# A change to a kernel

A Trainium2 kernel in raw Bass. Each change is traced through the code before it is run; then its result is given, and at the end why.

## The inputs

From the reference program:

~~~python
kernel_name = 'mk_flamingo_gated_d1_seqx_r8_08fc00'
~~~

The reference program's inputs, by name, type and shape:

~~~text
x: float32 [64, 128, 128]
ctx_768: float32 [64, 77, 96]
g_xattn: float32 [1]
g_ffn: float32 [1]
L0_xattn_Wq: float32 [128, 128]
L0_xattn_bq: float32 [128]
L0_xattn_Wk: float32 [96, 128]
L0_xattn_bk: float32 [128]
L0_xattn_Wv: float32 [96, 128]
L0_xattn_bv: float32 [128]
L0_xattn_Wo: float32 [128, 128]
L0_xattn_bo: float32 [128]
L0_ffn_router_w: float32 [32, 128]
L0_ffn_router_bias: float32 [32]
L0_ffn_gate_w: float32 [32, 128, 128]
L0_ffn_up_w: float32 [32, 128, 128]
L0_ffn_down_w: float32 [32, 128, 128]
L0_ffn_sgate_w: float32 [512, 128]
L0_ffn_sup_w: float32 [512, 128]
L0_ffn_sdown_w: float32 [128, 512]
~~~

## The kernel

This version passes the check below. Parts that the changes do not touch are left out, as marked.

~~~python
from contextlib import ExitStack
import concourse.bass as bass
from concourse import mybir
F32 = mybir.dt.float32
BF16 = mybir.dt.bfloat16
U32 = mybir.dt.uint32
I32 = mybir.dt.int32
ALU = mybir.AluOpType
ACT = mybir.ActivationFunctionType
AX_X = mybir.AxisListType.X
B, T, D = 64, 128, 128
NKV, CKV = 77, 96
NH = 16
HD = D // NH
CLAMP = 10000.0
EPS = 1e-5
E, H = 32, 128
TOPK = 4
HS = 512
NS = HS // 128
TOKENS = B * T
CHUNKS = B // 4
EARLY = 2
MID = 8
ROW = D + 2
STRIDE = TOKENS + 128
DUMMY = E * STRIDE
XROWS = DUMMY + 128
TILES = 288
U3 = 18
X_PARTS = (2, 14, 16, 32)
TG = TILES // U3
EAT = 20
TW = EAT + U3 + 2
EHALF = 12
PER = 2
UNIT_AT = (6, 14)
PADS_SP = 16
NOWHERE = 1 << 20
C_ID, C_TRI, C_ONE, C_IOTA, C_EOFF, C_T, C_DEST, C_STEP, C_PADD, C_P, C_MASK, C_IND, C_TIND, C_END = (
    0, 128, 256, 384, 416, 448, 468, 472, 476, 477, 478, 482, 490, 498)
W_Q, W_O, W_R, W_SG, W_SU, W_SD, W_END = 0, 128, 256, 288, 800, 1312, 1824
V_RB, V_BO, V_BQ, V_GX, V_GF, V_END = 0, 32, 160, 161, 162, 163
GH = 4
NG = NH // GH
GK = GH * NKV
CH = GK // 128
TAIL = GK - 128 * CH
FILLS = NG * CH // 4 + 1
GC = GH * HD + GH
GS = 4 * GC
def build(nc, x, ctxT, wkv, wts, vecs, consts, gu, dn, out):
    x_rows = nc.dram_tensor("x_rows", (XROWS, ROW), F32).ap()
    y_rows = nc.dram_tensor("y_rows", (TOKENS * TOPK, D), F32).ap()
    tab_dram = nc.dram_tensor("tab_dram", (TG, TW), I32).ap()
    with ExitStack() as stack:
        def sb(name, shape, dt=F32):
            return stack.enter_context(nc.sbuf_tensor(name, shape, dt))
        def sem(name):
            return stack.enter_context(nc.semaphore(name))
        def sems(name, n=2):
            return [sem(f"{name}{i}") for i in range(n)]
        cst = sb("cst", [128, C_END])
        w = sb("w", [128, W_END])
        vec = sb("vec", [128, V_END])
        wkv_sb = sb("wkv_sb", [CKV + 1, 2 * D])
        w_gu = sb("w_gu", [128, E * 2 * H])
        w_dn = sb("w_dn", [128, E * D])
        x_all = sb("x_all", [128, B * D])
        x2T_all = sb("x2T_all", [128, TOKENS])
# ... lines 71 to 78 left out
        ident = cst[:, C_ID:C_ID + 128]
# ... lines 80 to 135 left out
        tab_sb = sb("tab_sb", [1, TG * TW], I32)
        pad = sb("pad", [128, ROW])
        xin = sb("xin", [128, U3, ROW])
        xT = sb("xT", [128, 2, 128])
        sg = sb("sg", [128, 2, H])
        h = sb("h", [128, 2, H])
        hT = sb("hT", [128, 2, 128])
        y_sb = sb("y_sb", [128, U3, D])
        ssg = sb("ssg", [128, 2, 512])
        hs = sb("hs", [128, 2, 512])
        yld = w_gu[:, 0:16 * TOPK * D].rearrange("p (s q k d) -> p s q k d", s=4, q=4, k=TOPK)
        ps = stack.enter_context(nc.psum_tensor("ps", [128, 8, 512], F32))
        bank = [ps[:, i, :] for i in range(8)]
        ps_p, ps_o, ps_f, ps_b = bank[4:8]
        ps_xT, ps_gu, ps_hT, ps_dn, ps_g, ps_u, ps_y = bank[0], bank[1:3], bank[3], bank[4], bank[5], bank[6], bank[7]
        ov = ps[:, 5:7, :].rearrange("p b n -> p (b n)")[:, 0:NG * GS].rearrange("p (g c) -> p g c", c=GS)
        s_cst, s_w, s_vec, s_wkv, s_moe = sem("s_cst"), sem("s_w"), sem("s_vec"), sem("s_wkv"), sem("s_moe")
        s_x = sems("s_x", 4)
# ... lines 154 to 160 left out
        S = {n: sem(n) for n in names.split()}
# ... lines 162 to 165 left out
        t_step, t_tab, t_store, t_load, t_padded, t_padded2, t_basei = (sem(n) for n in (
            "t_step", "t_tab", "t_store", "t_load", "t_padded", "t_padded2", "t_basei"))
        xin_in, y_sent = sems("xin_in", U3), sems("y_sent", U3)
        xT_p, xT_d, gu_p, sg_d, h_d, hT_p, hT_d, dn_p, y_d = (sems(n, PER) for n in (
            "xT_p", "xT_d", "gu_p", "sg_d", "h_d", "hT_p", "hT_d", "dn_p", "y_d"))
        yld_in, out_sent = sems("yld_in", 4), sems("out_sent")
        sg_p, ssg_d, hs_d, sy_p, take_d, acc_d = (sem(n) for n in ("sg_p", "ssg_d", "hs_d", "sy_p", "take_d", "acc_d"))
        def need(eng, s, count):
            if not isinstance(count, int) or count > 0:
                eng.wait_ge(s, count)
        passed = sem("passed")
        half_d = sem("half_d")
        def need_first(eng, s, count):
            need(eng, s, count)
            if not isinstance(count, int):
                eng.sem_inc(passed, 1)
        def pipeline(eng, step):
            for i in range(-2, 4):
                step(i, i % 2, lambda k, i=i: 0 <= i + k < B)
            with eng.Fori(1, B // 4 - 1) as j:
                for u in range(4):
                    step(4 * j + u, u % 2, lambda k: True)
            for i in range(B - 4, B + 3):
                step(i, i % 2, lambda k, i=i: 0 <= i + k < B)
        def upto(m, u, each, slots=2):
            return each * ((m - u) // slots) if isinstance(m, int) else each // slots * (m - u)
        def counts(eng, j, last=0, dma=False):
            per_body, each = (1, 16) if dma else (U3 // PER, 1)
            return [None] * dma + [each * (per_body * j + k) if isinstance(j, int) else eng.to_reg(each * (per_body * j + k))
                    for k in range(0 if dma else -1, last + 1)]
        def tile_done(eng, places, n, u):
            need(eng, places[u % len(places)], n[u // len(places) + 2])
        def after(ins, places, n, u):
            count = n[u // len(places) + 2]
            return ins._wait_ge(places[u % len(places)], count)
        def bodies(body, fori):
            body(0, 0, 0, first=True)
            body(1, 0, 1)
            with fori(1, MID - 1) as c:
                body(2 * c, c, 0)
                body(2 * c + 1, c, 1)
            body(TG - 2, MID - 1, 0)
            body(TG - 1, MID - 1, 1, last=True)
        def numbers(eng, numbers_sb, at, n, top):
            return nc.values_load_multi_w_load_instructions(
                numbers_sb[0:1, bass.ds(at, n)], engines=[eng.engine], min_val=0, max_val=top,
                skip_runtime_bounds_check_because="the table is computed within its bounds")[1]
        block = stack.enter_context(nc.Block())
        @block.sync
        def _(sp):
            xv = x.rearrange("b t d -> t b d")
            def load_x(q):
                first, n = sum(X_PARTS[:q]), X_PARTS[q]
                sp.dma_start(x_all[:, first * D:(first + n) * D].rearrange("p (b d) -> p b d", d=D),
                             xv[:, first:first + n, :]).then_inc(s_x[q], 16)
            def load_ctx(m, u):
                sp.dma_start(ctx_sb[:, u, :], ctxT[:, bass.ds(m * NKV, NKV)]).then_inc(ctx_in[u], 16)
            load_x(0)
            sp.dma_start(vec[:, :], vecs).then_inc(s_vec, 16)
# ... lines 225 to 232 left out
            half = E * H
            later = {0: lambda: load_x(2),
                     1: lambda: load_x(3),
                     2: lambda: sp.dma_start(w_gu[:, 0:half], gu[:, 0:half]).then_inc(s_moe, 16),
                     3: lambda: sp.dma_start(w_gu[:, half:], gu[:, half:]).then_inc(s_moe, 16),
                     B - 4: lambda: sp.dma_start(w[:, W_SG:], wts[:, W_SG:]).then_inc(s_moe, 16),
                     B - 3: lambda: sp.dma_start(w_dn[:, :], dn).then_inc(s_moe, 16)}
            def step(i, u, has):
                if has(2) and not (isinstance(i, int) and i < 0):
                    need(sp, kv_p, i + 1)
                    load_ctx(i + 2, u)
                if isinstance(i, int) and i in later:
                    later[i]()
            pipeline(sp, step)
            sp.wait_ge(t_basei, 1)
            def paddings(e):
                for first in numbers(sp, basei, 4 * e, 4, XROWS - 128):
                    sp.dma_start(x_rows[bass.ds(first, 128), :], pad[:, :]).then_inc(t_padded, 16)
            with sp.Fori(0, 2) as e:
                paddings(e)
            sp.wait_ge(t_tab, 2)
            sp.dma_start(tab_dram, tab[0:TG, :]).then_inc(t_store, 16)
            with sp.Fori(2, PADS_SP // 4) as e:
                paddings(e)
            sp.wait_ge(t_store, 16)
            sp.dma_start(tab_sb[:, :], tab_dram.rearrange("(o n) k -> o (n k)", o=1)).then_inc(t_load, 16)
            sp.wait_ge(t_load, 16)
            sp.wait_ge(t_padded, 16 * (PADS_SP + 1))
            sp.wait_ge(t_padded2, 16 * (E - PADS_SP))
            for u in range(2):
                sp.wait_ge(sent[u], 64 * (B // 2))
            def load_tiles(j):
                firsts = numbers(sp, tab_sb, j * TW, U3, XROWS - 128)
                for u in range(U3):
                    need(sp, y_sent[u], 16 * j)
                    sp.dma_start(xin[:, u, :], x_rows[bass.ds(firsts[u], 128), :]).then_inc(xin_in[u], 16)
            load_tiles(0)
            with sp.Fori(1, TG) as j:
                load_tiles(j)
            for u in range(U3):
                sp.wait_ge(y_sent[u], 16 * TG)
            yv = y_rows.rearrange("(t p k) d -> p t (k d)", p=T, k=TOPK)
            outv = out.rearrange("b t d -> t b d")
            def load_y(c, v):
                if c >= 4:
                    sp.wait_ge(acc_d, c - 3)
                sp.dma_start(yld[:, v, :, :, :].rearrange("p q k d -> p q (k d)"),
                             yv[:, 4 * c:4 * c + 4, :]).then_inc(yld_in[v], 16)
            def store(c, v):
                sp.wait_ge(acc_d, c + 1)
                sp.dma_start(outv[:, 4 * c:4 * c + 4, :],
                             x_all[:, 4 * c * D:4 * (c + 1) * D].rearrange("p (q d) -> p q d", d=D)).then_inc(
                                 out_sent[v], 16)
# ... lines 286 to 291 left out
            for v in range(2):
                sp.wait_ge(out_sent[v], 16 * (CHUNKS // 2))
        @block.gpsimd
        def _(pool):
            pool.wait_ge(s_cst, 16)
            nc.gpsimd.tensor_copy(dest[:, 1, :], cst[:, C_DEST:C_DEST + TOPK]).then_inc(s_dest0, 1)
            nc.gpsimd.memset(pad[:, :], 0.0).then_inc(s_pad, 1)
            pool.wait_ge(s_pad, 1)
            nc.gpsimd.tensor_copy(pad[:, D:D + 1].bitcast(U32), cst[:, C_PADD:C_PADD + 1]).then_inc(s_pad, 2)
            pool.wait_ge(s_b2g, 1)
            pool.wait_ge(s_dest0, 1)
            def step(i, u, has):
                o = 1 - u
                if isinstance(i, int) and i in (-2, 0, 3):
                    for q in {-2: (0,), 0: (1,), 3: (2, 3)}[i]:
                        pool.wait_ge(s_x[q], 16)
                if has(0):
                    need_first(pool, xn_d, i + 1)
                    xi = x_all[:, bass.ds(i * D, D)]
                    nc.gpsimd.tensor_tensor(xi, xi, bias2[:, :], ALU.add).then_inc(xb_d, 1)
                if has(2):
                    m = i + 2
                    need(pool, rs1_d, m + 1)
                    need(pool, xnT_p, m - 1)
                    need_first(pool, xn_d, m)
                    nc.gpsimd.tensor_tensor(xc[:, :], x_all[:, bass.ds(m * D, D)],
                                            mv1[:, u, 0:1].broadcast_to([128, D]), ALU.subtract).then_inc(xc_d, 1)
                    need(pool, xc_d, m + 1)
                    nc.gpsimd.tensor_tensor(xn[:, u, :], xc[:, :], rs1[:, u:u + 1].broadcast_to([128, D]),
                                            ALU.mult).then_inc(xn_d, 1)
                if has(-3):
                    m, v = i - 3, o
                    need(pool, pos_d, m + 1)
                    nc.gpsimd.tensor_tensor(prod[:, :, :], onehot[:, :, :],
                                            pos[:, :].unsqueeze(1).broadcast_to([128, TOPK, E]),
                                            ALU.mult).then_inc(prod_d, 1)
                    need(pool, sent[v], upto(m, v, 64))
                    need_first(pool, dest_d, m)
                    nc.gpsimd.tensor_copy(payload[:, v, :, D:D + 1].rearrange("p k o -> p (k o)").bitcast(U32),
                                          dest[:, 1 - v, :]).then_inc(pidx_d, 1)
                    need(pool, pidx_d, m + 1)
                    nc.gpsimd.tensor_tensor(dest[:, v, :], dest[:, 1 - v, :], cst[:, C_STEP:C_STEP + TOPK],
                                            ALU.add).then_inc(dest_d, 1)
                    need_first(pool, slot_d, m + 1)
                    for k in range(TOPK):
                        nc.gpsimd.indirect_dma_start(
                            x_rows, bass.IndirectOffsetOnAxis(ap=slot[:, v, k:k + 1], axis=0),
                            payload[:, v, k, :], None).then_inc(sent[v], 16)
            pipeline(pool, step)
            def scatter(n, u):
                if u % 2 == 0:
                    need_first(pool, y_d[(u + 1) % PER], n[(u + 1) // PER + 2])
                nc.gpsimd.indirect_dma_start(
                    y_rows, bass.IndirectOffsetOnAxis(ap=xin[:, u, D:D + 1].bitcast(U32), axis=0), y_sb[:, u, :], None,
                    bounds_check=TOKENS * TOPK - 1, oob_is_err=False).then_inc(y_sent[u], 16)
            with pool.Fori(0, TG) as j:
                n = counts(pool, j, U3 // PER)
                for u in range(U3):
                    scatter(n, u)
        @block.scalar
        def _(act):
# ... lines 353 to 359 left out
            def step(i, u, has):
                o = 1 - u
                def relu(n):
                    p = prob[:, u, 2 * n:2 * n + 2, 0:128 * CH]
                    need(act, diff_d, 2 * i + n + 1)
                    nc.scalar.activation(p, p, ACT.Relu, scale=-1.0).then_inc(relu_d, 1)
                def relu_tails():
                    need(act, diff_d, 2 * i)
                    need(act, pt_p, FILLS * (i - 1))
                    nc.scalar.activation(ptail[:, o, :, 0:TAIL], prob[:, o, :, 128 * CH:GK], ACT.Relu,
                                         scale=-1.0).then_inc(relu_d, 1)
                def fill(f):
                    n = 4 if f < FILLS - 1 else NG // 2
                    need(act, pt_p, FILLS * (i - 1) + f + 1)
                    need(act, pv_p, FILLS * (i - 2) + f + 1)
                    nc.scalar.activation(pT[:, f, 0:n, :].rearrange("p a b -> p (a b)"), ps_p[:, 0:n * T], ACT.Exp,
                                         scale=-1.0).then_inc(pt_d, 1)
# ... lines 377 to 431 left out
                if has(-2):
                    need(act, x2T_p, i - 1)
                    need(act, lg_p, i - 2)
                    nc.scalar.copy(x2T[:, :], ps_b[:, 0:T]).then_inc(x2T_d, 1)
                    nc.scalar.copy(x2T_all[:, bass.ds((i - 2) * T, T)], ps_b[:, 0:T]).then_inc(x2Ta_d, 1)
            pipeline(act, step)
            nc.scalar.preload_act_table(ACT.Silu)
            def ssilu(n, u):
                need(act, sg_p, 2 * n + 1)
                need(act, hs_d, n - 1)
                nc.scalar.activation(ssg[:, u % 2, :], bank[u % 2][:, :], ACT.Silu).then_inc(ssg_d, 1)
            act.wait_ge(t_basei, 1)
            for n in range(4 * EARLY):
                if n % 2 == 0:
                    firsts = numbers(act, basei, PADS_SP + 2 * n, 4, XROWS - 128)
                for first in firsts[2 * (n % 2):2 * (n % 2) + 2]:
                    act.dma_start(x_rows[bass.ds(first, 128), :], pad[:, :]).then_inc(t_padded2, 16)
                ssilu(n, n % 4)
            def evac(n, u):
                tile_done(act, xT_p, n, u)
                nc.scalar.copy(xT[:, u % 2, :], ps_xT[:, 0:128]).then_inc(xT_d[u % PER], 1)
            def silu(n, u):
                tile_done(act, gu_p, n, u)
                nc.scalar.activation(sg[:, u % 2, :], ps_gu[u % 2][:, 0:H], ACT.Silu).then_inc(sg_d[u % PER], 1)
            def h_turned(n, u):
                tile_done(act, hT_p, n, u)
                nc.scalar.copy(hT[:, u % 2, :], ps_hT[:, 0:128]).then_inc(hT_d[u % PER], 1)
            def mixed_silu(j, k):
                unit = 4 * (EARLY + j) + k
                need(act, sg_p, 2 * unit + 1)
                need(act, hs_d, unit - 1)
                nc.scalar.activation(ssg[:, k % 2, :], ps_g[:, :], ACT.Silu).then_inc(ssg_d, 1)
            def body(j, c, half, first=False, last=False):
                n = counts(act, j, U3 // PER + 1)
                for u in range(U3):
                    silu(n, u)
                    if not (first and u == 0):
                        h_turned(n, u - 1)
                    if not (last and u >= U3 - 2):
                        evac(n, u + 2)
                    if u in UNIT_AT:
                        mixed_silu(c, 2 * half + UNIT_AT.index(u))
            for u in range(2):
                evac(counts(act, 0, 1), u)
            bodies(body, act.Fori)
            h_turned(counts(act, TG - 1, U3 // PER), U3 - 1)
            with act.Fori(EARLY + MID, CHUNKS) as j:
                for u in range(4):
                    ssilu(4 * j + u, u)
        @block.vector
        def _(dve):
            nc.vector.memset(ptail[:, :, :, :], 0.0).then_inc(s_zero, 1)
# ... lines 484 to 500 left out
            dve.wait_ge(s_tg, 1)
            nc.vector.tensor_scalar(bias2[:, :], vec[:, V_BO:V_BO + D], tg[:, 0:1], None, ALU.mult).then_inc(s_b2g, 1)
            dve.wait_ge(s_base0, 1)
            mask = cst[:, C_MASK:C_MASK + GH].unsqueeze(1).unsqueeze(3).broadcast_to([128, 2, GH, NKV])
            def step(i, u, has):
# ... lines 506 to 514 left out
                if has(2):
                    m = i + 2
                    nc.vector.bn_stats(st1[:, u, :], x_all[:, bass.ds(m * D, D)]).then_inc(st1_d, 1)
                if has(-2):
                    need(dve, rden_d, i - 1)
# ... lines 520 to 529 left out
                def maxima(n):
                    need(dve, s_p, 2 * i + n + 1)
                    nc.vector.reduce_max(mx[:, 2 * GH * n:2 * GH * (n + 1)].rearrange("p (g a) -> p g a", a=GH),
                                         ps[:, 2 * n:2 * n + 2, 0:GK].rearrange("p g (a k) -> p g a k", k=NKV),
                                         AX_X).then_inc(mx_d, 1)
# ... lines 535 to 571 left out
                def difference(n):
                    nc.vector.scalar_tensor_tensor(
                        out=prob[:, u, 2 * n:2 * n + 2, :].rearrange("p g (a k) -> p g a k", a=GH),
                        in0=ps[:, 2 * n:2 * n + 2, 0:GK].rearrange("p g (a k) -> p g a k", k=NKV), scalar=-CLAMP,
                        in1=mxc[:, 2 * GH * n:2 * GH * (n + 1)].rearrange("p (g a) -> p g a", a=GH).unsqueeze(
                            3).broadcast_to([128, 2, GH, NKV]),
                        op0=ALU.max, op1=ALU.subtract).then_inc(diff_d, 1)
# ... lines 579 to 621 left out
            def shared_hidden(n, u):
                need(dve, ssg_d, n + 1)
                need(dve, sg_p, 2 * n + 2)
                need(dve, sy_p, 4 * (n - 1))
                nc.vector.tensor_tensor(hs[:, u % 2, :], ssg[:, u % 2, :], bank[2 + u % 2][:, :],
                                        ALU.mult).then_inc(hs_d, 1)
            def take(c):
                for q in range(4):
                    xq = x_all[:, bass.ds((4 * c + q) * D, D)]
                    need(dve, sy_p, 16 * c + 12 + q + 1)
                    nc.vector.scalar_tensor_tensor(out=xq, in0=bank[4 + q][:, 0:D], scalar=tg[:, 1:2], in1=xq,
                                                   op0=ALU.mult, op1=ALU.add).then_inc(take_d, 1)
            steps = [0]
            def link(ins):
                steps[0] += 1
                ins.then_inc(t_step, 1)
                dve.wait_ge(t_step, steps[0])
# ... lines 639 to 655 left out
            link(nc.vector.reduce_sum(et[:, :], past[:, :, :], AX_X))
            nc.vector.tensor_scalar(tab[:, EAT:TW], et[:, :], float(E - 1), None, ALU.min).then_inc(t_tab, 1)
            shared_hidden(0, 0)
            half = [128, U3, E]
# ... lines 660 to 673 left out
            take(EARLY - 1)
            def hidden(n, u):
                tile_done(dve, sg_d, n, u)
                nc.vector.tensor_tensor(h[:, u % 2, :], sg[:, u % 2, :], ps_gu[u % 2][:, H:2 * H],
                                        ALU.mult).then_inc(h_d[u % PER], 1)
            def result(n, u):
                tile_done(dve, dn_p, n, u)
                nc.vector.tensor_scalar(y_sb[:, u % U3, :], ps_dn[:, 0:D], xin[:, u % U3, D + 1:ROW], None,
                                        ALU.mult).then_inc(y_d[u % PER], 1)
            def mixed_hidden(j, k):
                unit = 4 * (EARLY + j) + k
                need(dve, ssg_d, unit + 1)
                need(dve, sg_p, 2 * unit + 2)
                need(dve, sy_p, 4 * (unit - 1))
                nc.vector.tensor_tensor(hs[:, k % 2, :], ssg[:, k % 2, :], ps_u[:, :], ALU.mult).then_inc(hs_d, 1)
            def mixed_take(j):
                c = EARLY + j
                xs = x_all[:, bass.ds(c * 4 * D, 4 * D)]
                need(dve, sy_p, 16 * c + 16)
                nc.vector.scalar_tensor_tensor(out=xs, in0=ps_y[:, :], scalar=tg[:, 1:2], in1=xs,
                                               op0=ALU.mult, op1=ALU.add).then_inc(take_d, 4)
            def body(j, c, half, first=False, last=False):
                n = counts(dve, j, U3 // PER)
                for u in range(U3):
                    hidden(n, u)
                    if not (first and u < 2):
                        result(n, u - 2)
                    if u - 2 in UNIT_AT:
                        mixed_hidden(c, 2 * half + UNIT_AT.index(u - 2))
                if half:
                    mixed_take(c)
            bodies(body, dve.Fori)
            for u in range(2):
                result(counts(dve, TG), u - 2)
            def combine(c):
                dve.wait_ge(yld_in[c % 4], 16 * (c // 4 + 1))
                dve.wait_ge(take_d, 4 * (c + 1))
                xs = x_all[:, 4 * c * D:4 * (c + 1) * D].rearrange("p (q d) -> p q d", d=D)
                two, one = yld[:, c % 4, :, 0:2, :], yld[:, c % 4, :, 0, :]
                nc.vector.tensor_tensor(two, two, yld[:, c % 4, :, 2:4, :], ALU.add).then_inc(half_d, 1)
                dve.wait_ge(half_d, 2 * c + 1)
                nc.vector.tensor_tensor(one, one, yld[:, c % 4, :, 1, :], ALU.add).then_inc(half_d, 1)
                dve.wait_ge(half_d, 2 * c + 2)
                nc.vector.tensor_tensor(xs, xs, one, ALU.add).then_inc(acc_d, 1)
            late = EARLY + MID
            ready = 0
            for n in range(4 * late, B):
                shared_hidden(n, n % 4)
                if n % 4 == 0 and n > 4 * late:
                    take(n // 4 - 1)
                if n >= 4 * late + 4 and ready < n // 4:
                    combine(ready)
                    ready += 1
            take(CHUNKS - 1)
            for c in range(ready, CHUNKS):
                combine(c)
        @block.tensor
        def _(pe):
# ... lines 732 to 772 left out
                def keys_values():
                    if has(1):
                        m = i + 1
                        need(pe, ctx_in[o], upto(m, o, 16) + 16)
                        need(pe, vt_d, m)
                        for n in range(2):
                            r = nc.tensor.matmul(ps_f[:, n * NKV:(n + 1) * NKV], wkv_sb[:, n * D:(n + 1) * D], ctx_sb[:, o, :],
                                                 start=True, stop=True)
                        r.then_inc(kv_p, 1)
# ... lines 782 to 846 left out
            pipeline(pe, step)
            def shared_up(c, n, u):
                need(pe, ssg_d, n - 1)
                need(pe, hs_d, n - 1)
                for which, (at, bk) in enumerate(((W_SG, u % 2), (W_SU, 2 + u % 2))):
                    nc.tensor.matmul(bank[bk][:, :], w[:, at + 128 * u:at + 128 * (u + 1)],
                                     x2T_all[:, bass.ds(c * 512, 512)], start=True, stop=True).then_inc(sg_p, 1)
            def shared_down(n, u):
                need(pe, hs_d, n + 1)
                for q in range(4):
                    if u == 0:
                        need(pe, take_d, n - 4 + q + 1)
                    nc.tensor.matmul(bank[4 + q][:, 0:D], hs[:, u % 2, q * 128:(q + 1) * 128],
                                     w[:, W_SD + 128 * u:W_SD + 128 * (u + 1)], start=u == 0,
                                     stop=u == NS - 1).then_inc(sy_p, 1)
            pe.wait_ge(s_moe, 64)
            pe.wait_ge(base_d, B)
            pe.wait_ge(x2Ta_d, B)
            shared_up(0, 0, 0)
# ... lines 866 to 868 left out
            shared_down(4 * EARLY - 1, 3)
            pe.wait_ge(take_d, 4 * EARLY)
            pe.wait_ge(t_load, 16)
            def turn_x(n16, n, u):
                if u > 0:
                    tile_done(pe, xT_d, n, u - 1)
                after(nc.tensor.transpose(ps_xT[:, 0:128], xin[:, u % U3, 0:D], ident),
                      xin_in, n16, u).then_inc(xT_p[u % PER], 1)
            def gate_up(n, u, e):
                after(nc.tensor.matmul(ps_gu[u % 2][:, 0:2 * H], xT[:, u % 2, :], w_gu[:, bass.ds(e * (2 * H), 2 * H)],
                                       start=True, stop=True), xT_d, n, u).then_inc(gu_p[u % PER], 1)
            def turn_h(n, u):
                after(nc.tensor.transpose(ps_hT[:, 0:128], h[:, u % 2, :], ident),
                      h_d, n, u).then_inc(hT_p[u % PER], 1)
            def down(n, u, e):
                tile_done(pe, y_d, n, u - 1)
                after(nc.tensor.matmul(ps_dn[:, 0:D], hT[:, u % 2, :], w_dn[:, bass.ds(e * D, D)], start=True,
                                       stop=True), hT_d, n, u).then_inc(dn_p[u % PER], 1)
            def units(j, k):
                unit = 4 * (EARLY + j) + k
                return unit if isinstance(unit, int) else pe.to_reg(unit)
            def mixed_gate(j, k):
                unit = units(j, k)
                nc.tensor.matmul(ps_g[:, :], w[:, W_SG + 128 * k:W_SG + 128 * (k + 1)],
                                 x2T_all[:, bass.ds((EARLY + j) * 512, 512)], start=True,
                                 stop=True)._wait_ge(ssg_d, unit).then_inc(sg_p, 1)
            def mixed_up(j, k):
                unit = units(j, k)
                nc.tensor.matmul(ps_u[:, :], w[:, W_SU + 128 * k:W_SU + 128 * (k + 1)],
                                 x2T_all[:, bass.ds((EARLY + j) * 512, 512)], start=True,
                                 stop=True)._wait_ge(hs_d, unit).then_inc(sg_p, 1)
            def mixed_down(j, k):
                unit = 4 * (EARLY + j) + k
                need(pe, hs_d, unit + 1)
                if k == 0:
                    need(pe, take_d, unit)
                for q in range(4):
                    nc.tensor.matmul(ps_y[:, q * D:(q + 1) * D], hs[:, k % 2, q * 128:(q + 1) * 128],
                                     w[:, W_SD + 128 * k:W_SD + 128 * (k + 1)], start=k == 0 and q == 0,
                                     stop=k == NS - 1 and q == 3).then_inc(sy_p, 1)
            def body(j, c, half, first=False, last=False):
                es = numbers(pe, tab_sb, j * TW + EAT, EHALF, E - 1)
                n, n16 = counts(pe, j, U3 // PER + 1), counts(pe, j, 2, dma=True)
                for u in range(U3):
                    gate_up(n, u, es[u + 2])
                    if u in UNIT_AT:
                        mixed_gate(c, 2 * half + UNIT_AT.index(u))
                    if u - 1 in UNIT_AT:
                        mixed_up(c, 2 * half + UNIT_AT.index(u - 1))
                    if not (first and u < 2):
                        down(n, u - 2, es[u])
                    if not (first and u == 0):
                        turn_h(n, u - 1)
                    if not (last and u >= U3 - 2):
                        turn_x(n16, n, u + 2)
                    if u - 3 in UNIT_AT:
                        mixed_down(c, 2 * half + UNIT_AT.index(u - 3))
                    if u == EHALF - 3:
                        es = es + numbers(pe, tab_sb, j * TW + EAT + EHALF, U3 + 2 - EHALF, E - 1)
                if last:
                    n = counts(pe, j, U3 // PER)
                    down(n, U3 - 2, es[U3])
                    turn_h(n, U3 - 1)
                    down(n, U3 - 1, es[U3 + 1])
            for u in range(2):
                turn_x(counts(pe, 0, 1, dma=True), counts(pe, 0, 1), u)
            bodies(body, pe.Fori)
            for u in range(PER):
                pe.wait_ge(y_d[u], TILES // PER)
            pe.wait_ge(take_d, 4 * (EARLY + MID))
            first = 4 * (EARLY + MID)
            shared_up(EARLY + MID, first, 0)
            for n in range(first + 1, B):
                shared_up(n // 4, n, n % 4)
                shared_down(n - 1, (n - 1) % 4)
            shared_down(B - 1, 3)
def kernel(**inp):
    import numpy as np
    import concourse.bacc as bacc
    from concourse.bass_utils import run_bass_kernel_spmd as run
    def arr(name):
        return np.asarray(inp[name])
    def rep(v):
        return np.broadcast_to(v, (128, v.size))
    p = np.arange(128)
    f = np.float32
    consts = np.zeros((128, C_END), f)
    consts[:, C_ID:C_ID + 128] = np.eye(128, dtype=f)
    consts[:, C_TRI:C_TRI + 128] = (p[:, None] < p[None, :])
    consts[:, C_ONE:C_ONE + 128] = 1
    consts[:, C_IOTA:C_IOTA + E] = np.arange(E)
    consts[:, C_EOFF:C_EOFF + E] = np.arange(E) * STRIDE
    consts[:, C_T:C_T + U3 + 2] = U3 * p[:, None] + np.arange(-2, U3)
    consts[:, C_DEST:C_DEST + TOPK] = p[:, None] * TOPK + np.arange(TOPK)
    consts[:, C_STEP:C_STEP + TOPK] = T * TOPK
    consts[:, C_PADD] = NOWHERE
    consts[:, C_P] = p
    consts[:, C_MASK:C_MASK + GH] = (p[:, None] // HD % GH == np.arange(GH))
    row = p[:, None] + 128 * np.arange(CH)
    consts[:, C_IND:C_IND + CH * GH] = (row[:, :, None] // NKV == np.arange(GH)).reshape(128, -1)
    for m in range(2):
        head = (128 * CH + np.arange(TAIL)) // NKV
        consts[64 * m:64 * m + TAIL, C_TIND + m * GH:C_TIND + (m + 1) * GH] = head[:, None] == np.arange(GH)
    sd = arr("L0_ffn_sdown_w").T.reshape(NS, 128, D).transpose(1, 0, 2).reshape(128, HS)
    wts = np.concatenate([arr("L0_xattn_Wq"), arr("L0_xattn_Wo"), arr("L0_ffn_router_w").T,
                          arr("L0_ffn_sgate_w").T, arr("L0_ffn_sup_w").T, sd], axis=1)
    vecs = np.concatenate([rep(arr("L0_ffn_router_bias")), rep(arr("L0_xattn_bo")),
                           arr("L0_xattn_bq")[:, None], rep(arr("g_xattn")), rep(arr("g_ffn"))], axis=1)
    ctxT = np.ones((CKV + 1, B * NKV), f)
    ctxT[:CKV] = arr("ctx_768").transpose(2, 0, 1).reshape(CKV, B * NKV)
    wkv = np.concatenate([np.concatenate([arr("L0_xattn_W" + c), arr("L0_xattn_b" + c)[None, :]]) for c in "kv"],
                         axis=1)
    gu = np.concatenate([arr("L0_ffn_gate_w"), arr("L0_ffn_up_w")], axis=1).transpose(2, 0, 1).reshape(D, E * 2 * H)
    dn = arr("L0_ffn_down_w").transpose(2, 0, 1).reshape(H, E * D)
    ins = {
        "x": arr("x"),
        "ctxT": ctxT, "wkv": wkv,
        "wts": wts, "vecs": vecs, "consts": consts, "gu": gu, "dn": dn,
    }
    ins = {k: np.ascontiguousarray(v) for k, v in ins.items()}
    nc = bacc.Bacc("TRN2", target_bir_lowering=False, num_devices=1)
    aps = [nc.dram_tensor(f"in_{k}", v.shape, mybir.dt.from_np(v.dtype), kind="ExternalInput").ap()
           for k, v in ins.items()]
    out = nc.dram_tensor("out", (B, T, D), F32, kind="ExternalOutput").ap()
    build(nc, *aps, out)
    r = run(nc, [{f"in_{k}": v for k, v in ins.items()}], core_ids=[0])
    return r.results[0]["out"]
~~~

## The check

Each version is built for the chip and then run in the instruction-level simulator with its race detector on. The run must end, and the outputs must be finite and agree with the reference within bounds. A version can fail by a data race, a semaphore race, a deadlock, NaN or inf, wrong values, a read of memory that it has not written, or a refusal by the build. The simulator fills memory that was never written with NaN and refuses most reads of bytes that still belong to an earlier tile.

## Change 1, to the kernel above

~~~diff
--- before.py
+++ after.py
@@ -21,7 +21,7 @@
 TOKENS = B * T
 CHUNKS = B // 4
 EARLY = 2
-MID = 8
+MID = 14
 ROW = D + 2
 STRIDE = TOKENS + 128
 DUMMY = E * STRIDE
@@ -34,7 +34,7 @@
 TW = EAT + U3 + 2
 EHALF = 12
 PER = 2
-UNIT_AT = (6, 14)
+UNIT_AT = (1, 5, 9, 13)
 PADS_SP = 16
 NOWHERE = 1 << 20
 C_ID, C_TRI, C_ONE, C_IOTA, C_EOFF, C_T, C_DEST, C_STEP, C_PADD, C_P, C_MASK, C_IND, C_TIND, C_END = (
@@ -64,7 +64,8 @@
         w = sb("w", [128, W_END])
         vec = sb("vec", [128, V_END])
         wkv_sb = sb("wkv_sb", [CKV + 1, 2 * D])
-        w_gu = sb("w_gu", [128, E * 2 * H])
+        moe = sb("moe", [128, 16 * TOPK * D])
+        w_t = moe[:, 0:U3 * 2 * H].rearrange("p (u c) -> p u c", u=U3)
         w_dn = sb("w_dn", [128, E * D])
         x_all = sb("x_all", [128, B * D])
         x2T_all = sb("x2T_all", [128, TOKENS])
@@ -138,16 +139,15 @@
         xin = sb("xin", [128, U3, ROW])
         xT = sb("xT", [128, 2, 128])
         sg = sb("sg", [128, 2, H])
-        h = sb("h", [128, 2, H])
         hT = sb("hT", [128, 2, 128])
         y_sb = sb("y_sb", [128, U3, D])
         ssg = sb("ssg", [128, 2, 512])
         hs = sb("hs", [128, 2, 512])
-        yld = w_gu[:, 0:16 * TOPK * D].rearrange("p (s q k d) -> p s q k d", s=4, q=4, k=TOPK)
+        yld = moe[:, :].rearrange("p (s q k d) -> p s q k d", s=4, q=4, k=TOPK)
         ps = stack.enter_context(nc.psum_tensor("ps", [128, 8, 512], F32))
         bank = [ps[:, i, :] for i in range(8)]
         ps_p, ps_o, ps_f, ps_b = bank[4:8]
-        ps_xT, ps_gu, ps_hT, ps_dn, ps_g, ps_u, ps_y = bank[0], bank[1:3], bank[3], bank[4], bank[5], bank[6], bank[7]
+        ps_xT, ps_gu, ps_dn, ps_g, ps_u, ps_y = (bank[0], bank[3]), bank[1:3], bank[4], bank[5], bank[6], bank[7]
         ov = ps[:, 5:7, :].rearrange("p b n -> p (b n)")[:, 0:NG * GS].rearrange("p (g c) -> p g c", c=GS)
         s_cst, s_w, s_vec, s_wkv, s_moe = sem("s_cst"), sem("s_w"), sem("s_vec"), sem("s_wkv"), sem("s_moe")
         s_x = sems("s_x", 4)
@@ -166,8 +166,8 @@
         t_step, t_tab, t_store, t_load, t_padded, t_padded2, t_basei = (sem(n) for n in (
             "t_step", "t_tab", "t_store", "t_load", "t_padded", "t_padded2", "t_basei"))
         xin_in, y_sent = sems("xin_in", U3), sems("y_sent", U3)
-        xT_p, xT_d, gu_p, sg_d, h_d, hT_p, hT_d, dn_p, y_d = (sems(n, PER) for n in (
-            "xT_p", "xT_d", "gu_p", "sg_d", "h_d", "hT_p", "hT_d", "dn_p", "y_d"))
+        xT_p, xT_d, gate_p, up_p, sg_d, hT_d, dn_p, y_d = (sems(n, PER) for n in (
+            "xT_p", "xT_d", "gate_p", "up_p", "sg_d", "hT_d", "dn_p", "y_d"))
         yld_in, out_sent = sems("yld_in", 4), sems("out_sent")
         sg_p, ssg_d, hs_d, sy_p, take_d, acc_d = (sem(n) for n in ("sg_p", "ssg_d", "hs_d", "sy_p", "take_d", "acc_d"))
         def need(eng, s, count):
@@ -190,7 +190,7 @@
         def upto(m, u, each, slots=2):
             return each * ((m - u) // slots) if isinstance(m, int) else each // slots * (m - u)
         def counts(eng, j, last=0, dma=False):
-            per_body, each = (1, 16) if dma else (U3 // PER, 1)
+            per_body, each = (1, 32) if dma else (U3 // PER, 1)
             return [None] * dma + [each * (per_body * j + k) if isinstance(j, int) else eng.to_reg(each * (per_body * j + k))
                     for k in range(0 if dma else -1, last + 1)]
         def tile_done(eng, places, n, u):
@@ -199,13 +199,10 @@
             count = n[u // len(places) + 2]
             return ins._wait_ge(places[u % len(places)], count)
         def bodies(body, fori):
-            body(0, 0, 0, first=True)
-            body(1, 0, 1)
-            with fori(1, MID - 1) as c:
-                body(2 * c, c, 0)
-                body(2 * c + 1, c, 1)
-            body(TG - 2, MID - 1, 0)
-            body(TG - 1, MID - 1, 1, last=True)
+            body(0, first=True)
+            with fori(1, MID + 1) as j:
+                body(j, mixed=True)
+            body(TG - 1, last=True)
         def numbers(eng, numbers_sb, at, n, top):
             return nc.values_load_multi_w_load_instructions(
                 numbers_sb[0:1, bass.ds(at, n)], engines=[eng.engine], min_val=0, max_val=top,
@@ -233,8 +230,6 @@
             half = E * H
             later = {0: lambda: load_x(2),
                      1: lambda: load_x(3),
-                     2: lambda: sp.dma_start(w_gu[:, 0:half], gu[:, 0:half]).then_inc(s_moe, 16),
-                     3: lambda: sp.dma_start(w_gu[:, half:], gu[:, half:]).then_inc(s_moe, 16),
                      B - 4: lambda: sp.dma_start(w[:, W_SG:], wts[:, W_SG:]).then_inc(s_moe, 16),
                      B - 3: lambda: sp.dma_start(w_dn[:, :], dn).then_inc(s_moe, 16)}
             def step(i, u, has):
@@ -263,8 +258,10 @@
                 sp.wait_ge(sent[u], 64 * (B // 2))
             def load_tiles(j):
                 firsts = numbers(sp, tab_sb, j * TW, U3, XROWS - 128)
+                es = numbers(sp, tab_sb, j * TW + EAT, U3 + 2, E - 1)
                 for u in range(U3):
                     need(sp, y_sent[u], 16 * j)
+                    sp.dma_start(w_t[:, u, :], gu[:, bass.ds(es[u + 2] * (2 * H), 2 * H)]).then_inc(xin_in[u], 16)
                     sp.dma_start(xin[:, u, :], x_rows[bass.ds(firsts[u], 128), :]).then_inc(xin_in[u], 16)
             load_tiles(0)
             with sp.Fori(1, TG) as j:
@@ -449,35 +446,26 @@
                 ssilu(n, n % 4)
             def evac(n, u):
                 tile_done(act, xT_p, n, u)
-                nc.scalar.copy(xT[:, u % 2, :], ps_xT[:, 0:128]).then_inc(xT_d[u % PER], 1)
+                nc.scalar.copy(xT[:, u % 2, :], ps_xT[u % 2][:, 0:128]).then_inc(xT_d[u % PER], 1)
             def silu(n, u):
-                tile_done(act, gu_p, n, u)
+                tile_done(act, gate_p, n, u)
                 nc.scalar.activation(sg[:, u % 2, :], ps_gu[u % 2][:, 0:H], ACT.Silu).then_inc(sg_d[u % PER], 1)
-            def h_turned(n, u):
-                tile_done(act, hT_p, n, u)
-                nc.scalar.copy(hT[:, u % 2, :], ps_hT[:, 0:128]).then_inc(hT_d[u % PER], 1)
             def mixed_silu(j, k):
-                unit = 4 * (EARLY + j) + k
+                unit = 4 * (EARLY + j - 1) + k
                 need(act, sg_p, 2 * unit + 1)
                 need(act, hs_d, unit - 1)
                 nc.scalar.activation(ssg[:, k % 2, :], ps_g[:, :], ACT.Silu).then_inc(ssg_d, 1)
-            def body(j, c, half, first=False, last=False):
+            def body(j, first=False, last=False, mixed=False):
                 n = counts(act, j, U3 // PER + 1)
                 for u in range(U3):
                     silu(n, u)
-                    if not (first and u == 0):
-                        h_turned(n, u - 1)
                     if not (last and u >= U3 - 2):
                         evac(n, u + 2)
-                    if u in UNIT_AT:
-                        mixed_silu(c, 2 * half + UNIT_AT.index(u))
+                    if mixed and u in UNIT_AT:
+                        mixed_silu(j, UNIT_AT.index(u))
             for u in range(2):
                 evac(counts(act, 0, 1), u)
             bodies(body, act.Fori)
-            h_turned(counts(act, TG - 1, U3 // PER), U3 - 1)
-            with act.Fori(EARLY + MID, CHUNKS) as j:
-                for u in range(4):
-                    ssilu(4 * j + u, u)
         @block.vector
         def _(dve):
             nc.vector.memset(ptail[:, :, :, :], 0.0).then_inc(s_zero, 1)
@@ -674,34 +662,35 @@
             take(EARLY - 1)
             def hidden(n, u):
                 tile_done(dve, sg_d, n, u)
-                nc.vector.tensor_tensor(h[:, u % 2, :], sg[:, u % 2, :], ps_gu[u % 2][:, H:2 * H],
-                                        ALU.mult).then_inc(h_d[u % PER], 1)
+                tile_done(dve, up_p, n, u)
+                nc.vector.tensor_tensor(hT[:, u % 2, :], sg[:, u % 2, :], ps_gu[u % 2][:, H:2 * H],
+                                        ALU.mult).then_inc(hT_d[u % PER], 1)
             def result(n, u):
                 tile_done(dve, dn_p, n, u)
                 nc.vector.tensor_scalar(y_sb[:, u % U3, :], ps_dn[:, 0:D], xin[:, u % U3, D + 1:ROW], None,
                                         ALU.mult).then_inc(y_d[u % PER], 1)
             def mixed_hidden(j, k):
-                unit = 4 * (EARLY + j) + k
+                unit = 4 * (EARLY + j - 1) + k
                 need(dve, ssg_d, unit + 1)
                 need(dve, sg_p, 2 * unit + 2)
                 need(dve, sy_p, 4 * (unit - 1))
                 nc.vector.tensor_tensor(hs[:, k % 2, :], ssg[:, k % 2, :], ps_u[:, :], ALU.mult).then_inc(hs_d, 1)
             def mixed_take(j):
-                c = EARLY + j
+                c = EARLY + j - 1
                 xs = x_all[:, bass.ds(c * 4 * D, 4 * D)]
                 need(dve, sy_p, 16 * c + 16)
                 nc.vector.scalar_tensor_tensor(out=xs, in0=ps_y[:, :], scalar=tg[:, 1:2], in1=xs,
                                                op0=ALU.mult, op1=ALU.add).then_inc(take_d, 4)
-            def body(j, c, half, first=False, last=False):
+            def body(j, first=False, last=False, mixed=False):
                 n = counts(dve, j, U3 // PER)
                 for u in range(U3):
-                    hidden(n, u)
                     if not (first and u < 2):
                         result(n, u - 2)
-                    if u - 2 in UNIT_AT:
-                        mixed_hidden(c, 2 * half + UNIT_AT.index(u - 2))
-                if half:
-                    mixed_take(c)
+                    hidden(n, u)
+                    if mixed and u - 2 in UNIT_AT:
+                        mixed_hidden(j, UNIT_AT.index(u - 2))
+                if mixed:
+                    mixed_take(j)
             bodies(body, dve.Fori)
             for u in range(2):
                 result(counts(dve, TG), u - 2)
@@ -715,17 +704,7 @@
                 nc.vector.tensor_tensor(one, one, yld[:, c % 4, :, 1, :], ALU.add).then_inc(half_d, 1)
                 dve.wait_ge(half_d, 2 * c + 2)
                 nc.vector.tensor_tensor(xs, xs, one, ALU.add).then_inc(acc_d, 1)
-            late = EARLY + MID
-            ready = 0
-            for n in range(4 * late, B):
-                shared_hidden(n, n % 4)
-                if n % 4 == 0 and n > 4 * late:
-                    take(n // 4 - 1)
-                if n >= 4 * late + 4 and ready < n // 4:
-                    combine(ready)
-                    ready += 1
-            take(CHUNKS - 1)
-            for c in range(ready, CHUNKS):
+            for c in range(CHUNKS):
                 combine(c)
         @block.tensor
         def _(pe):
@@ -859,7 +838,7 @@
                     nc.tensor.matmul(bank[4 + q][:, 0:D], hs[:, u % 2, q * 128:(q + 1) * 128],
                                      w[:, W_SD + 128 * u:W_SD + 128 * (u + 1)], start=u == 0,
                                      stop=u == NS - 1).then_inc(sy_p, 1)
-            pe.wait_ge(s_moe, 64)
+            pe.wait_ge(s_moe, 32)
             pe.wait_ge(base_d, B)
             pe.wait_ge(x2Ta_d, B)
             shared_up(0, 0, 0)
@@ -870,35 +849,34 @@
             pe.wait_ge(take_d, 4 * EARLY)
             pe.wait_ge(t_load, 16)
             def turn_x(n16, n, u):
-                if u > 0:
-                    tile_done(pe, xT_d, n, u - 1)
-                after(nc.tensor.transpose(ps_xT[:, 0:128], xin[:, u % U3, 0:D], ident),
+                if u > 1:
+                    tile_done(pe, xT_d, n, u - 2)
+                after(nc.tensor.transpose(ps_xT[u % 2][:, 0:128], xin[:, u % U3, 0:D], ident),
                       xin_in, n16, u).then_inc(xT_p[u % PER], 1)
-            def gate_up(n, u, e):
-                after(nc.tensor.matmul(ps_gu[u % 2][:, 0:2 * H], xT[:, u % 2, :], w_gu[:, bass.ds(e * (2 * H), 2 * H)],
-                                       start=True, stop=True), xT_d, n, u).then_inc(gu_p[u % PER], 1)
-            def turn_h(n, u):
-                after(nc.tensor.transpose(ps_hT[:, 0:128], h[:, u % 2, :], ident),
-                      h_d, n, u).then_inc(hT_p[u % PER], 1)
+            def gate_up(n, u):
+                after(nc.tensor.matmul(ps_gu[u % 2][:, 0:H], w_t[:, u % U3, 0:H], xT[:, u % 2, :],
+                                       start=True, stop=True), xT_d, n, u).then_inc(gate_p[u % PER], 1)
+                nc.tensor.matmul(ps_gu[u % 2][:, H:2 * H], w_t[:, u % U3, H:2 * H], xT[:, u % 2, :],
+                                 start=True, stop=True).then_inc(up_p[u % PER], 1)
             def down(n, u, e):
                 tile_done(pe, y_d, n, u - 1)
                 after(nc.tensor.matmul(ps_dn[:, 0:D], hT[:, u % 2, :], w_dn[:, bass.ds(e * D, D)], start=True,
                                        stop=True), hT_d, n, u).then_inc(dn_p[u % PER], 1)
             def units(j, k):
-                unit = 4 * (EARLY + j) + k
+                unit = 4 * (EARLY + j - 1) + k
                 return unit if isinstance(unit, int) else pe.to_reg(unit)
             def mixed_gate(j, k):
                 unit = units(j, k)
                 nc.tensor.matmul(ps_g[:, :], w[:, W_SG + 128 * k:W_SG + 128 * (k + 1)],
-                                 x2T_all[:, bass.ds((EARLY + j) * 512, 512)], start=True,
+                                 x2T_all[:, bass.ds((EARLY + j - 1) * 512, 512)], start=True,
                                  stop=True)._wait_ge(ssg_d, unit).then_inc(sg_p, 1)
             def mixed_up(j, k):
                 unit = units(j, k)
                 nc.tensor.matmul(ps_u[:, :], w[:, W_SU + 128 * k:W_SU + 128 * (k + 1)],
-                                 x2T_all[:, bass.ds((EARLY + j) * 512, 512)], start=True,
+                                 x2T_all[:, bass.ds((EARLY + j - 1) * 512, 512)], start=True,
                                  stop=True)._wait_ge(hs_d, unit).then_inc(sg_p, 1)
             def mixed_down(j, k):
-                unit = 4 * (EARLY + j) + k
+                unit = 4 * (EARLY + j - 1) + k
                 need(pe, hs_d, unit + 1)
                 if k == 0:
                     need(pe, take_d, unit)
@@ -906,42 +884,30 @@
                     nc.tensor.matmul(ps_y[:, q * D:(q + 1) * D], hs[:, k % 2, q * 128:(q + 1) * 128],
                                      w[:, W_SD + 128 * k:W_SD + 128 * (k + 1)], start=k == 0 and q == 0,
                                      stop=k == NS - 1 and q == 3).then_inc(sy_p, 1)
-            def body(j, c, half, first=False, last=False):
+            def body(j, first=False, last=False, mixed=False):
                 es = numbers(pe, tab_sb, j * TW + EAT, EHALF, E - 1)
                 n, n16 = counts(pe, j, U3 // PER + 1), counts(pe, j, 2, dma=True)
                 for u in range(U3):
-                    gate_up(n, u, es[u + 2])
-                    if u in UNIT_AT:
-                        mixed_gate(c, 2 * half + UNIT_AT.index(u))
-                    if u - 1 in UNIT_AT:
-                        mixed_up(c, 2 * half + UNIT_AT.index(u - 1))
                     if not (first and u < 2):
                         down(n, u - 2, es[u])
-                    if not (first and u == 0):
-                        turn_h(n, u - 1)
+                    gate_up(n, u)
+                    if mixed and u in UNIT_AT:
+                        mixed_gate(j, UNIT_AT.index(u))
+                    if mixed and u - 1 in UNIT_AT:
+                        mixed_up(j, UNIT_AT.index(u - 1))
                     if not (last and u >= U3 - 2):
                         turn_x(n16, n, u + 2)
-                    if u - 3 in UNIT_AT:
-                        mixed_down(c, 2 * half + UNIT_AT.index(u - 3))
+                    if mixed and u - 3 in UNIT_AT:
+                        mixed_down(j, UNIT_AT.index(u - 3))
                     if u == EHALF - 3:
                         es = es + numbers(pe, tab_sb, j * TW + EAT + EHALF, U3 + 2 - EHALF, E - 1)
                 if last:
                     n = counts(pe, j, U3 // PER)
                     down(n, U3 - 2, es[U3])
-                    turn_h(n, U3 - 1)
                     down(n, U3 - 1, es[U3 + 1])
             for u in range(2):
                 turn_x(counts(pe, 0, 1, dma=True), counts(pe, 0, 1), u)
             bodies(body, pe.Fori)
-            for u in range(PER):
-                pe.wait_ge(y_d[u], TILES // PER)
-            pe.wait_ge(take_d, 4 * (EARLY + MID))
-            first = 4 * (EARLY + MID)
-            shared_up(EARLY + MID, first, 0)
-            for n in range(first + 1, B):
-                shared_up(n // 4, n, n % 4)
-                shared_down(n - 1, (n - 1) % 4)
-            shared_down(B - 1, 3)
 def kernel(**inp):
     import numpy as np
     import concourse.bacc as bacc
~~~

### Trace

1. Hunks in order.
- `MID` 8 to 14; `UNIT_AT` to (1, 5, 9, 13).
- `w_gu` becomes `moe`; view `w_t` [128, 18, 256]; `h` removed; `yld` now views `moe`.
- PSUM: `ps_xT` = banks 0 and 3, `ps_gu` = banks 1 and 2, `ps_hT` gone.
- Semaphores: `gu_p` split into `gate_p`, `up_p`; `h_d`, `hT_p` gone.
- `counts`: DMA step 16 to 32. `bodies`: 0, loop 1..14, 15.
- SP: two `s_moe` loads removed; `load_tiles` adds `es` and a `w_t` DMA on `xin_in[u]`.
- ACT: `evac` reads `ps_xT[u % 2]`, `silu` waits on `gate_p`; `h_turned` and late loop removed.
- DVE: `hidden` writes `hT`, also waits on `up_p`; `result` precedes `hidden`; late loop removed.
- PE: `s_moe` wait 32; `turn_x` waits on tile u-2; `gate_up` is two matmuls; `down` precedes `gate_up`; late part removed.

2. Constants. TG = 288/18 = 16, so bodies 0, 1..14 and 15 cover all. Mixed chunks c = 2 + j - 1 = 2..15; with the two early ones that is CHUNKS = 16. `take_d` ends at 8 + 14·4 = 64, which `combine(15)` needs. `s_moe` has two printed increments of 16, matching 32. The old 64 was four printed loads, so no hidden increment exists. `moe` has 16·4·128 = 8192 floats, as `w_gu` had (32·256); `w_t` takes 4608. SBUF does not grow.

3. Helper arithmetic. `n[i]` = 9j + i - 1, so `tile_done(places, n, u)` waits `places[u % 2]` ≥ 9j + u//2 + 1: global tile g = 18j + u done. `n16[i]` = 32(j + i - 1), so `after(..., xin_in, n16, u)` waits 32(j + u//18 + 1): 32 for j = 0, u = 0; 32(j+2) for u + 2 = 18, the next body's slot 0. Both DMAs add 16, so 32 per trip is the full count. Can trip j+1 fill trip j's count? `need(sp, y_sent[u], 16 * j)` holds the next pair until the tile is scattered, which is after the wait passed. Closed.

4. `w_t`. Read after write: `gate_up(g)` waits `xT_d(g)`, from `evac(g)`, which waits `xT_p(g)`, from `turn_x(g)`, which waited for both DMAs. Write after read: the reload waits `y_sent[u]`, behind `y_d`, `dn_p`, `hT_d`, `up_p` of that tile, so both matmuls are complete. Expert index: `C_T` runs from -2, so `es[u + 2]` is tile u, as before; the slice ends at most at 31·256 + 256 = 8192. SP now loads 18 + 20 values per trip; the Trainium skill does not say how many registers a sequencer has, so that stays open. `yld` loads follow `sp.wait_ge(y_sent[u], 16 * TG)`, which frees `w_t`.

5. Values. `matmul(ps_gu[..][:, 0:H], w_t[:, u, 0:H], xT)` gives [H, tokens], K = D = 128. The product in `hT` is [H, tokens], the left operand `down` needs. `hidden` has one PSUM input. The second `start=True` clears bits only, and nothing accumulates; the gate data stays.

6. The split `gate_up`. The lines:
`matmul(ps_gu[u % 2][:, 0:H], ...)` with `.then_inc(gate_p[u % PER], 1)`;
`matmul(ps_gu[u % 2][:, H:2 * H], ...)` with no wait, `.then_inc(up_p[u % PER], 1)`;
ACT: `tile_done(act, gate_p, n, u)`, then `activation(sg[...], ps_gu[u % 2][:, 0:H], ACT.Silu)`.
Run j = 0, u = 0: bank 1. The gate matmul completes, `gate_p[0]` = 1, `silu` is released and reads columns 0..127 of bank 1 on all 128 partitions. The up matmul writes columns 128..255 of bank 1 on all 128 partitions.
Does anything order the read against the up write? ACT never waits on `up_p`. Its earlier instructions, `evac(0)` and `evac(1)`, wait on `xT_p` counts raised before this `gate_up`. The up matmul carries no wait on `sg_d`. In middle trips, ACT's previous instruction is `evac(u+1)` or `mixed_silu`, whose producers PE issued in step u-1, before `gate_up(u)`. Neither side orders the other, for any of the 288 tiles.
The Trainium skill, "PSUM — Partial Sum Buffer", states that a TensorE write and a ScalarE read on one bank × quadrant collide even at disjoint columns, and that PSUM must be guarded by bank, not address. Before the change one matmul wrote both halves and `gu_p` rose after it. The bytes differ, the bank is shared: an unordered bank conflict, first on tile 0.

7. Reuse of `ps_gu`. `gate_up(g)` overwrites the bank `hidden(g-2)` read. `down(g-2)` now comes just before and waits `hT_d(g-2)`. The Trainium skill, "TensorE: Matmul & The Clock Gate", states matmuls start and end in program order, so the gate write follows. `hidden(g-2)` followed `sg_d(g-2)`, covering ACT's read too. ACT against DVE in one bank: `hidden(g)` waits `sg_d(g)`.

8. `sg`, `hT`, `xT`. `silu(g)` overwrites `sg` read by `hidden(g-2)`; `gate_p(g)` is behind `hT_d(g-2)` by step 7. `hidden(g)` overwrites `hT` read by `down(g-2)`; `result(g-2)` just before waits `dn_p(g-2)`, and `up_p(g)` implies it as well. `evac(g)` overwrites `xT` read by `gate_up(g-2)`; `turn_x(g)` is issued after both of those matmuls, so `xT_p(g)` covers them.

9. `ps_xT`. `turn_x(g)` waits `xT_d(g-2)`, the last reader of that bank. The unguarded u = 0, 1 occur only in the prologue. Bank 3 was last read by early `shared_hidden` of unit 7; `shared_down(7, 3)` waits `hs_d` ≥ 8 before the transposes. Banks 4 to 7 are released by `pe.wait_ge(take_d, 4 * EARLY)`.

10. Progress with four units per body, j = 1, units 8..11. PE: gate at u = 1, 5, 9, 13; up at 2, 6, 10, 14; down at 4, 8, 12, 16. ACT `mixed_silu` at 1, 5, 9, 13; DVE `mixed_hidden` at 3, 7, 11, 15. `mixed_gate` unit 8 needs `ssg_d` ≥ 8 (early gives 8); `mixed_silu` needs `sg_p` ≥ 17, given by that gate. `mixed_hidden` needs `sg_p` ≥ 18 (PE step 2) and `sy_p` ≥ 28. `mixed_down` at step 4 needs `hs_d` ≥ 9 from DVE step 3, whose other needs, `down(1)` and `gate_up(3)`, lie in PE step 3. `mixed_take(1)` needs `sy_p` ≥ 48, reached at PE step 16; body 2's k = 0 needs `take_d` ≥ 12, given at the end of DVE body 1. For j = 14: units 60..63, `sy_p` 256. No cycle. `turn_x` of slot 0 for the next body (step 16) needs the scatter of tile 0, which waits `y_d` of tile 1, done at step 3.

11. Removed blocks. The late waits on `y_d` and `take_d` guarded the late `shared_up`, which goes with them. The tail `down(16)`, `down(17)` is served by `hidden(16)`, `hidden(17)` and the two trailing `result` calls. The lines that use `load_y` and `store` are left out.

12. Weighing. Values, counts and progress hold. One fault is printed: step 6, `silu` released by `gate_p` while the up matmul writes the same bank, unordered on every schedule and met at tile 0. An earlier refusal over SP's 38 loaded values is possible but not shown by any printed line. The forecast is a data race, as a PSUM bank conflict on bank 1.

Verdict before the run: it fails with a data race (chance of passing: 15 in 100).

### Result

The version failed with a data race.

~~~text
PsumBankConflict: PSUM bank conflict (core 0): Activation READ(ps) and the earlier PE WRITE(ps) both use PSUM bank 1, partitions 0-31, and nothing orders them: the earlier instruction is PE instruction #2868 and engine Activation is only synchronized with PE instructions through #2867.
Prior Instruction I-4921 :  PE Matmult out=[dt.float32@ps_set+640:[[4096, 128], [1, 128]]] in=[dt.float32@xT_set:[[256, 128], [1, 128]], dt.float32@moe_set+128:[[8192, 128], [1, 128]]] start_tensor_calc=True stop_tensor_calc=True tile_size=(128, 128) tile_position=(0, 0)  update:S[up_p0]++1
Current Instruction I-2201 : ACT Activation wait:S[gate_p0]>=1 out=[dt.float32@sg_set:[[256, 128], [1, 128]]] in=[dt.float32@ps_set+512:[[4096, 128], [1, 128]], 0, 1, 0] func=ActivationFunctionType.Silu  update:S[sg_d0]++1
~~~

## Trying a fix

Step 6 found this. Activation I-2201, waiting `gate_p0>=1`, reads `ps_set+512`; PE I-4921 writes `ps_set+640` in the same bank 1 and raises `up_p0`. It is PE #2868, while Activation is ordered only through #2867, the gate matmul. `silu` must wait on `up_p`, since all eight banks are in use.

~~~diff
--- before.py
+++ after.py
@@ -449,5 +449,5 @@
                 nc.scalar.copy(xT[:, u % 2, :], ps_xT[u % 2][:, 0:128]).then_inc(xT_d[u % PER], 1)
             def silu(n, u):
-                tile_done(act, gate_p, n, u)
+                tile_done(act, up_p, n, u)
                 nc.scalar.activation(sg[:, u % 2, :], ps_gu[u % 2][:, 0:H], ACT.Silu).then_inc(sg_d[u % PER], 1)
             def mixed_silu(j, k):
~~~

`up_p` rises once per tile with the same parity and count as `gate_p`, and PE completes the gate matmul first, so `silu` follows both writes. The up matmul has no wait of its own, so no cycle arises. `gate_p` stays as an unread counter. Steps 7 to 10 order the reuse of `ps_gu`, `sg`, `hT` and `xT`. A later fault hidden by this early stop, perhaps in the `w_t` or `yld` reuse, is the remaining risk and is small. Chance of passing: 88 in 100.

The patched version passed the check.

The pass confirms that waiting on `up_p` orders `silu` behind both writes to the shared bank; the patched version was not run on a chip. It cures the fault and gives up the overlap of `silu` with the up matmul. "`silu` must wait on `up_p`" is too strong: an up matmul waiting on `sg_d` would order the pair too. The wait of `hidden` on `up_p` is now redundant. No other printed place needs mending.

## Why change 1 failed

The deciding rule comes from the Trainium skill, "PSUM — Partial Sum Buffer": two engines on one bank × quadrant collide even at disjoint columns, so PSUM is guarded by bank, not by address.

Before the change one matmul wrote `0:2 * H` and `gu_p` rose on its completion, which protected the same read. A chip would be harmed when the two overlap: that page reports the `PSUM_COLLISION` error and wrong data for colliding readers.

The trace in hindsight. Step 6 decided it, by the real cause, on the tile and the bank that it forecast.

The doubt of steps 4 and 12 over SP's 18 + 20 = 38 loaded values is settled for the build: the failing version ran, and the patched version leaves `load_tiles` unchanged. Step 2's "no hidden increment" on `s_moe` was inferred from the old 64 over left-out SP lines. Step 9's wait on `hs_d` ≥ 8 is printed, but most of the early calls before it are left out. The eight `ssilu` calls behind step 10's "early gives 8" are printed, in `for n in range(4 * EARLY)`; most of the PE and DVE calls that feed them are not. The passing run showed no second fault.

To carry over. When one matmul is split into two that write the same PSUM bank, check that every ScalarE or VectorE read or write of that bank is ordered against both, for instance by waiting for an increment on the last of them. Disjoint columns do not separate two engines within one bank × quadrant.
